# A change to a kernel

A Trainium2 kernel in raw Bass. Each change is traced through the code before it is run; then its result is given, and at the end why.

## The inputs

The reference program's inputs, by name, type and shape:

~~~text
x: float32 [4, 1024, 512]
ctx_1024: float32 [4, 1024, 512]
itok_BxS_8_8191: int32 [4, 1024]
itok_BxS2_1_8191: int32 [4, 1024]
mask_BxSxS2_if1: int32 [4, 1024, 1024]
g_xattn: float32 [1]
g_ffn: float32 [1]
L0_xattn_W_q: float32 [512, 512]
L0_xattn_W_k: float32 [512, 512]
L0_xattn_W_v: float32 [512, 512]
L0_xattn_W_o: float32 [512, 512]
L0_ffn_gamma_light: float32 [512]
L0_ffn_wq_light: float32 [512, 512]
L0_ffn_wkv_light: float32 [512, 1024]
L0_ffn_wo_light: float32 [512, 512]
L0_ffn_q_routing_token: float32 [512]
L0_ffn_kv_routing_token: float32 [512]
L0_ffn_gamma_heavy: float32 [512]
L0_ffn_wq_heavy: float32 [512, 512]
L0_ffn_wkv_heavy: float32 [1024, 512]
L0_ffn_wo_heavy: float32 [512, 512]
~~~

## The kernel

This version passes the check below. Parts that the changes do not touch are left out, as marked.

~~~python
from contextlib import ExitStack
import numpy as np
import concourse.bass as bass
from concourse import mybir
F32 = mybir.dt.float32
F16 = mybir.dt.float16
I32 = mybir.dt.int32
ALU = mybir.AluOpType
ACT = mybir.ActivationFunctionType
AX = mybir.AxisListType
P = 128
B, S, D = 4, 1024, 512
NT = S // P
KT = D // P
XH, XD = 16, D // 16
GH = P // XD
NG = XH // GH
FH, FD = 8, D // 8
HP = FH // 2
NQ = 512
# ... lines 21 to 31 left out
    def sb(self, name, shape, dt=F32):
        return self.ctx.enter_context(self.nc.sbuf_tensor(f"{self.phase}_{name}", shape, dt))
    def ps(self, name, shape, dt=F32):
        return self.ctx.enter_context(self.nc.psum_tensor(f"{self.phase}_{name}", shape, dt))
    def sem(self, name):
        return self.ctx.enter_context(self.nc.semaphore(f"{self.phase}_{name}"))
def prime(eng, *sems):
    for sem in sems:
        eng.sem_inc(sem, 1)
def after(eng, sem, count):
    eng.wait_ge(sem, count + 1)
def alone(eng, passed):
    eng.sem_inc(passed, 1)
class Chain:
    def __init__(self, eng, sem, base=0):
        self.eng, self.sem, self.base, self.n = eng, sem, base, 0
# ... lines 48 to 53 left out
def prepare_weights(nc, t, keep):
    with ExitStack() as ctx:
# ... lines 56 to 71 left out
        stored = m.sem("stored")
# ... lines 73 to 124 left out
        def _(act):
# ... lines 126 to 133 left out
            for n in range(N_TURN):
# ... lines 135 to 137 left out
                if which >= 4:
                    act.activation(dst, tp[:, n % 2].rearrange("p o c -> p (o c)"), ACT.Copy,
                                   scale=gam[:, 1, kt:kt + 1]).then_inc(copied, 1)
# ... lines 141 to 173 left out
def cross_attention(nc, t, keep, batches=B):
    with ExitStack() as ctx:
# ... lines 176 to 179 left out
        prob = m.sb("prob", [P, 3, S])
        prob_t = m.sb("prob_t", [P, 2, GH, NT, 2 * P])
        attn_t = m.sb("attn_t", [P, NG, S])
        w_qk = m.sb("w_qk", [P, 2, KT, P])
        w_v = m.sb("w_v", [P, KT, P])
        part = m.sb("part", [P, 2, S], F16)
        q_stack = m.sb("q_stack", [P, 2, GH, S], F16)
        k_stack = m.sb("k_stack", [P, 2, GH, S], F16)
        v_g = m.sb("v_g", [P, NT, P])
        neg_max = m.sb("neg_max", [P, NT * GH])
        row_sum = m.sb("row_sum", [P, NT * GH])
        den = m.sb("den", [P, 2, GH])
        inv = m.sb("inv", [P, 2, GH])
# ... lines 193 to 210 left out
        score_ps = m.ps("score_ps", [P, 2, S])
        turn_ps = m.ps("turn_ps", [P, 2, KT, P])
        attn_ps = m.ps("attn_ps", [P, 512])
        spare_ps = m.ps("spare_ps", [P, 512])
# ... lines 215 to 217 left out
        w_qk_in, w_v_in, w_o_in = m.sem("w_qk_in"), m.sem("w_v_in"), m.sem("w_o_in")
        dve_did, pool_did = m.sem("dve_did"), m.sem("pool_did")
        turned, turned_out = m.sem("turned"), m.sem("turned_out")
        qk_made, v_made = m.sem("qk_made"), m.sem("v_made")
        high_done, low_done, v_out = m.sem("high_done"), m.sem("low_done"), m.sem("v_out")
        scored, biased, exped = m.sem("scored"), m.sem("biased"), m.sem("exped")
        turn_a, turn_b, out_a, out_b = m.sem("turn_a"), m.sem("turn_b"), m.sem("out_a"), m.sem("out_b")
        den_made, inverted, widened = m.sem("den_made"), m.sem("inverted"), m.sem("widened")
        den_turned, den_out = m.sem("den_turned"), m.sem("den_out")
        attended, normed = m.sem("attended"), m.sem("normed")
        projected, x1_made = m.sem("projected"), m.sem("x1_made")
        passed = m.sem("passed")
        block = ctx.enter_context(nc.Block())
        STEPS = NT * GH
        ALL = NG * STEPS
        PER_PAIR = 2 * GH
        GP = STEPS // PER_PAIR
        PAIRS = ALL // PER_PAIR
        QK_PARTS = NG * 4
        V_PARTS = NG * 2
        LN_MARKS = 3 * NT + 1
        TO_END = LN_MARKS + 2 + 2 * NT
        TO_SQUARES = TO_END + LN_MARKS + NT + 1
        DVE_BATCH = TO_SQUARES + 2 * NT + 1 + NT
        POOL_BATCH = 3
        TURNS = 3 * NT
        WINDOWS = [("v", 0), ("v", 1), ("k", 0), ("k", 1), None, ("q", 0), ("q", 1), None]
        WINDOW_AT = (3, 6)
        ATTEND_AT = {1: (0, 3), 2: (3, 6), 5: (6, NT)}
        def window_of(n, stage):
            for w, at in enumerate(WINDOW_AT):
                first = n - stage
                if first >= 0 and first % PER_PAIR == at:
                    g, pair = divmod(first // PER_PAIR, GP)
                    kind = WINDOWS[2 * pair + w]
                    if kind and (kind[0] == "v" or g + 1 < NG):
                        return (g + (kind[0] != "v"), *kind)
            return None
        def qk_part(g, kind, c):
            return 4 * g + 2 * (kind == "q") + c
        @block.sync
        def _(sp):
            def load_qk(g):
                sp.dma_start(w_qk[:], t["xattn_wt"][g, 0:2].rearrange("i p k o -> p i k o")).then_inc(w_qk_in, 16)
# ... lines 262 to 268 stand in the diff
                    for j in range(GH):
                        which = r // 2 if kind == "k" else r % 2
                        stack = k_stack if kind == "k" else q_stack
                        sp.dma_start(stack[r * XD:(r + 1) * XD, g % 2, j, cols],
                                     part[j * XD:(j + 1) * XD, which, cols]
                                     ).then_inc(k_in if kind == "k" else q_in[c], 16)
            with sp.Fori(0, batches) as b:
                load_qk(0)
                load_v(0)
                sp.dma_start(cs, t["ctx_1024"][bass.ds(b, 1)].rearrange("a (t p) d -> p (a t) d", p=P)).then_inc(c_in, 16)
                sp.dma_start(xs, t["x"][bass.ds(b, 1)].rearrange("a (t p) d -> p (a t) d", p=P)).then_inc(x_in, 16)
                sp.dma_start(kpos_i, t["itok_BxS2_1_8191"][bass.ds(b, 1)].to_broadcast([P, S])).then_inc(pos_in, 16)
                sp.dma_start(pos_i[:], t["itok_BxS_8_8191"][bass.ds(b, 1)].rearrange("a (t p) -> p (a t)", p=P),
                             allow_slow_non_contiguous=True).then_inc(pos_in, 16)
                sp.dma_start(mask, t["mask_BxSxS2_if1"][bass.ds(b, 1)].rearrange("a (t p) s -> p (a t) s", p=P)
                             ).then_inc(mask_in, 16)
                stack_up(b, 0, "k", 1)
                stack_up(b, 0, "q", 0)
                stack_up(b, 0, "q", 1)
                for g in range(NG):
                    if g + 1 < NG:
                        sp.wait_ge(qk_made, b * QK_PARTS + 4 * g + 4)
                        load_qk(g + 1)
                        sp.wait_ge(v_made, b * V_PARTS + 2 * g + 2)
                        load_v(g + 1)
                        stack_up(b, g + 1, "k", 1)
                        stack_up(b, g + 1, "q", 0)
                        stack_up(b, g + 1, "q", 1)
                after(sp, attended, (b + 1) * PAIRS)
                sp.dma_start(xs, t["x"][bass.ds(b, 1)].rearrange("a (t p) d -> p (a t) d", p=P)).then_inc(x_again, 16)
                sp.dma_start(wo_t, t["xattn_wo_t"]).then_inc(w_o_in, 16)
                for i, n in enumerate(("L0_ffn_q_routing_token", "L0_ffn_kv_routing_token")):
                    sp.dma_start(tokens[:, i], t[n].rearrange("(a n) -> a n", a=1).to_broadcast([P, D])
                                 ).then_inc(w_o_in, 16)
                sp.wait_ge(dve_did, (b + 1) * DVE_BATCH)
                sp.dma_start(t["x1"][bass.ds(b, 1)].rearrange("a (t p) d -> p (a t) d", p=P), cs).then_inc(out_stored, 16)
                sp.dma_start(t["yn"][bass.ds(b, 1)].rearrange("a (t p) d -> p (a t) d", p=P), xs).then_inc(out_stored, 16)
                after(sp, turned_out, (b + 1) * TURNS)
                sp.dma_start(t["yn_t"][bass.ds(b, 1)].rearrange("a p k s -> p (a k) s"), xn_t[:]).then_inc(out_stored, 16)
                sp.wait_ge(out_stored, (b + 1) * 48)
                alone(sp, passed)
        @block.gpsimd
        def _(pool):
            prime(pool, widened)
            with pool.Fori(0, batches) as b:
                def power(slot, at):
                    pool.wait_ge(dve_did, b * DVE_BATCH + at)
# ... lines 316 to 318 left out
                for q in range(NG * NT):
                    pool.wait_ge(exped, b * ALL + (q + 1) * GH)
                    alone(pool, passed)
                    cols = q % NT * GH
                    nc.gpsimd.tensor_scalar(den[:, q % 2], row_sum[:, cols:cols + GH], 1.0, 1.0,
                                            ALU.add, ALU.mult).then_inc(den_made, 1)
                    after(pool, den_turned, b * NG * NT + max(q - 1, 0))
                    pool.wait_ge(inverted, b * NG * NT + q + 1)
                    alone(pool, passed)
                    nc.gpsimd.tensor_scalar(den_wide[:, q % 2],
                                            inv[:, q % 2].unsqueeze(2).to_broadcast([P, GH, XD]), 1.0, 1.0,
                                            ALU.mult, ALU.mult).then_inc(widened, 1)
# ... lines 331 to 333 left out
        def _(act):
            prime(act, turned_out, out_a, den_out)
            with act.Fori(0, batches) as b:
                def turn_out(first, dst):
                    for i in range(NT):
                        act.wait_ge(turned, b * TURNS + first + i + 1)
                        act.activation(dst[:, :, i * P:(i + 1) * P], turn_ps[:, i % 2], ACT.Copy).then_inc(turned_out, 1)
                def high(g, kind, c, src):
                    act.wait_ge(qk_made, b * QK_PARTS + qk_part(g, kind, c) + 1)
                    if kind == "q" and c == 0:
                        act.wait_ge(k_in, (b * NG + g + 1) * 256)
                    elif kind == "k" and c == 0:
                        if g:
                            for h in range(2):
                                act.wait_ge(q_in[h], (b * NG + g) * 256)
                        else:
                            after(act, scored, b * ALL)
                    act.activation(part[:, 0, c * 512:(c + 1) * 512], src, ACT.Copy).then_inc(high_done, 1)
                def expo(n):
                    after(act, biased, b * ALL + n + 1)
                    s = n % STEPS
                    act.activation(prob[:, n % 3], prob[:, n % 3], ACT.Exp, scale=-1.0, bias=neg_max[:, s:s + 1],
                                   accum_out=row_sum[:, s:s + 1]).then_inc(exped, 1)
                def inverse_out(pair):
                    after(act, den_turned, b * NG * NT + 2 * pair + 2)
                    after(act, normed, b * PAIRS + pair)
                    act.activation(den_t[:], spare_ps[:, 0:2 * P], ACT.Copy).then_inc(den_out, 1)
# ... lines 361 to 365 left out
                for n in range(ALL):
# ... lines 367 to 372 left out
                    half = n // GH % 2
# ... lines 374 to 388 left out
        def _(dve):
            prime(dve, normed, biased, x1_made, out_b, low_done)
            with dve.Fori(0, batches) as b:
# ... lines 392 to 405 left out
                def low(g, kind, c, src):
                    dve.wait_ge(high_done, b * QK_PARTS + qk_part(g, kind, c) + 1)
                    cols = slice(c * 512, (c + 1) * 512)
                    dve.tensor_tensor(part[:, 1, cols], src, part[:, 0, cols], ALU.subtract).then_inc(low_done, 1)
                def bias(n):
                    g, s = divmod(n, STEPS)
                    qt, j = divmod(s, GH)
# ... lines 413 to 416 left out
                    dve.tensor_tensor_reduce(out=prob[:, n % 3], in0=dist[:, qt], in1=score_ps[:, n % 2],
                                             scale=keep["slopes"][:, g * GH + j:g * GH + j + 1], scalar=3.0e38,
                                             op0=ALU.add, op1=ALU.min,
                                             accum_out=neg_max[:, s:s + 1]).then_inc(biased, 1)
                def invert(q):
                    dve.wait_ge(den_made, b * NG * NT + q + 1)
                    after(dve, widened, b * NG * NT + max(q - 1, 0))
                    dve.reciprocal(inv[:, q % 2], den[:, q % 2]).then_inc(inverted, 1)
                def norm(pair):
                    g, at = divmod(pair, GP)
                    after(dve, attended, b * PAIRS + pair + 1)
                    after(dve, den_out, b * PAIRS + pair + 1)
                    dve.tensor_tensor(attn_t[:, g, at * 2 * P:(at + 1) * 2 * P], attn_ps[:, 0:2 * P], den_t[:],
                                      ALU.mult).then_inc(normed, 1)
# ... lines 431 to 502 left out
                def project(g, kind, c, out, k):
                    w, src = (1, ctx_t) if kind == "k" else (0, xn_t)
                    ins = pe.matmul(out, w_qk[:, w, k], src[:, k, c * 512:(c + 1) * 512], start=k == 0, stop=k == KT - 1)
                    if k == KT - 1:
                        ins.then_inc(qk_made, 1)
                def fill(w, stage):
                    g, kind, c = w
                    if stage == 0:
                        if kind == "v":
                            after(pe, low_done, b * QK_PARTS + 4 * g + 4)
                            pe.wait_ge(w_v_in, (b * NG + g + 1) * 16)
                            if c:
                                pe.wait_ge(v_out, b * V_PARTS + 2 * g + 1)
                        else:
                            pe.wait_ge(v_out, b * V_PARTS + 2 * g)
                            after(pe, low_done, b * QK_PARTS + qk_part(g, kind, c))
                            pe.wait_ge(w_qk_in, (b * NG + g + 1) * 16)
                        after(pe, den_out, b * PAIRS + done_pairs[0])
                    if kind == "v":
                        for i in range(2):
                            i += 2 * stage
                            for k in range(KT):
                                ins = pe.matmul(spare_ps[:, i * P:(i + 1) * P], ctx_t[:, k, (4 * c + i) * P:(4 * c + i + 1) * P],
                                                w_v[:, k], start=k == 0, stop=k == KT - 1)
                        if stage:
                            ins.then_inc(v_made, 1)
                    else:
                        for k in range(2):
                            project(g, kind, c, spare_ps[:], 2 * stage + k)
                def score(n):
                    g, s = divmod(n, STEPS)
                    qt, j = divmod(s, GH)
                    if n >= 2:
                        after(pe, biased, b * ALL + n - 1)
                    if s == 0:
                        pe.wait_ge(k_in, (b * NG + g + 1) * 256)
                        pe.wait_ge(q_in[0], (b * NG + g + 1) * 256)
                    if s == STEPS // 2:
                        pe.wait_ge(q_in[1], (b * NG + g + 1) * 256)
                    for c in range(2):
                        ins = pe.matmul(score_ps[:, n % 2, c * 512:(c + 1) * 512], q_stack[:, g % 2, j, qt * P:(qt + 1) * P],
                                        k_stack[:, g % 2, j, c * 512:(c + 1) * 512], start=True, stop=True)
                    ins.then_inc(scored, 1)
# ... lines 546 to 551 left out
                def attend(pair, first, last):
                    if first == 0:
                        after(pe, out_a, b * ALL + (pair + 1) * PER_PAIR)
                        after(pe, out_b, b * ALL + (pair + 1) * PER_PAIR)
                        after(pe, normed, b * PAIRS + pair)
                        if pair % GP == 0:
                            pe.wait_ge(v_out, b * V_PARTS + (pair // GP) * 2 + 2)
                    for k in range(first, last):
                        for j in range(GH):
                            ins = pe.matmul(attn_ps[j * XD:(j + 1) * XD, 0:2 * P], v_g[:, k, j * XD:(j + 1) * XD],
                                            prob_t[:, pair % 2, j, k], start=k == 0, stop=k == NT - 1)
                    if last == NT:
                        ins.then_inc(attended, 1)
# ... lines 565 to 627 left out
        y_t = m.sb("y_t", [P, 2, KT, D])
# ... lines 629 to 631 left out
        prob = m.sb("prob", [P, 2, 2, HP, P])
        prob_t = m.sb("prob_t", [P, 2, 2, HP, P])
        attn_t = m.sb("attn_t", [P, 2, HP, P])
        top = m.sb("top", [P, 2, FH])
        total = m.sb("total", [P, 2, FH])
        inv = m.sb("inv", [P, 2, FH])
        score_ps = m.ps("score_ps", [P, 2, HP, P])
        turn_ps = m.ps("turn_ps", [P, 2, HP, P])
        attn_ps = m.ps("attn_ps", [P, HP, P])
        proj_ps = m.ps("proj_ps", [P, 2, D])
        w_in, stored, passed = m.sem("w_in"), m.sem("stored"), m.sem("passed")
        y_in = [m.sem(f"y_in{half}") for half in range(2)]
        x_in = [m.sem(f"x_in{half}") for half in range(2)]
        projected, proj_out = m.sem("projected"), m.sem("proj_out")
        scored, topped, shifted, exped = m.sem("scored"), m.sem("topped"), m.sem("shifted"), m.sem("exped")
        summed, inverted, scaled = m.sem("summed"), m.sem("inverted"), m.sem("scaled")
        turned, turned_out, attended, attn_out = m.sem("turned"), m.sem("turned_out"), m.sem("attended"), m.sem("attn_out")
# ... lines 649 to 787 left out
def route(nc, t, keep):
    with ExitStack() as ctx:
        m = Memory(nc, ctx, "r")
        G = 2 * B
# ... lines 792 to 802 left out
        score = m.sb("score", [P, G, NT])
# ... lines 804 to 811 left out
        rows = m.sb("rows", [P, 2, NT, D])
        sum_ps = m.ps("sum_ps", [P, 512])
        turn_ps = m.ps("turn_ps", [P, 512])
        dve_did, act_did, pe_did, pool_did = m.sem("dve_did"), m.sem("act_did"), m.sem("pe_did"), m.sem("pool_did")
        exped, summed, added, logged = m.sem("exped"), m.sem("summed"), m.sem("added"), m.sem("logged")
        step_did = m.sem("step_did")
        score_out, scores_in, rows_in, scattered = m.sem("score_out"), m.sem("scores_in"), [m.sem(f"rows_in{b}") for b in range(B)], [m.sem(f"scattered{b}") for b in range(B)]
        shifted, renewed, scored, ranked = m.sem("shifted"), m.sem("renewed"), m.sem("scored"), m.sem("ranked")
# ... lines 820 to 892 left out
        def _(act):
            with act.Fori(0, N) as i:
                act.wait_ge(step_did, i * 4 + 3)
                act.activation(e[:], x[:], ACT.Exp).then_inc(exped, 1)
# ... lines 897 to 899 left out
            act.activation(score[:], x[:], ACT.Exp).then_inc(scored, 1)
        @block.tensor
        def _(pe):
            with pe.Fori(0, N) as i:
                pe.wait_ge(summed, i + 1)
                pe.matmul(sum_ps[:, 0:G], keep["ones"][:], part_sum[:], start=True, stop=True).then_inc(added, 1)
            pe.wait_ge(scored, 1)
            pe.transpose(turn_ps[0:B * NT, 0:P], score[:, 0:B].rearrange("p b t -> p (b t)"), keep["ident"][:]
                         ).then_inc(pe_did, 1)
        @block.gpsimd
        def _(pool):
            pool.wait_ge(dve_did, 6)
            nc.gpsimd.partition_all_reduce(s_max[:], part_max[:], P, bass.bass_isa.ReduceOp.max).then_inc(pool_did, 1)
            pool.wait_ge(ranked, 1)
            for b in range(B):
                pool.wait_ge(rows_in[b], 16)
                for i in range(NT):
                    nc.gpsimd.indirect_dma_start(
                        t["q_rows"], bass.IndirectOffsetOnAxis(keep["place"][:, b, i:i + 1], 0),
                        rows[:, b % 2, i], None, bounds_check=B * NQ - 1, oob_is_err=False).then_inc(scattered[b], 16)
            for b in range(B):
                pool.wait_ge(scattered[b], 16 * NT)
        @block.sync
        def _(sp):
            for b in range(2):
                sp.dma_start(rows[:, b], t["yn"][b].rearrange("(t p) d -> p t d", p=P)).then_inc(rows_in[b], 16)
            sp.wait_ge(dve_did, 12)
            sp.dma_start(t["scores"], score_rows[:]).then_inc(score_out, 16)
            sp.wait_ge(score_out, 16)
            sp.dma_start(all_scores[:], t["scores"].unsqueeze(0).to_broadcast([P, B * NT, P])).then_inc(scores_in, 16)
            for b in range(2, B):
                sp.wait_ge(scattered[b - 2], 16 * NT)
                sp.dma_start(rows[:, b % 2], t["yn"][b].rearrange("(t p) d -> p t d", p=P)).then_inc(rows_in[b], 16)
def heavy_attention(nc, t, keep):
    with ExitStack() as ctx:
        m = Memory(nc, ctx, "h")
        QT = NQ // P
# ... lines 937 to 1002 stand in the diff
                sp.wait_ge(stored, (b + 1) * 16)
                alone(sp, passed)
        @block.gpsimd
# ... lines 1006 to 1114 stand in the diff
                    for k in range(KT):
                        ins = pe.transpose(turn_ps[:, i % 2, k], q_rows[:, i, k * P:(k + 1) * P], keep["ident"][:])
                    ins.then_inc(rows_turned, 1)
# ... lines 1118 to 1189 stand in the diff
                    for k in range(HP):
                        ins = pe.matmul(score_ps[:, i % 2, 0:D], attn_t[:, k, i * P:(i + 1) * P], w_o[:, k],
                                        start=k == 0, stop=k == HP - 1)
                    ins.then_inc(projected, 1)
def combine(nc, t, keep):
    with ExitStack() as ctx:
        m = Memory(nc, ctx, "c")
        mid = m.sb("mid", [P, B, NT, D])
        routed = m.sb("routed", [P, B, NT, D])
        mid_in = [m.sem(f"mid_in{b}") for b in range(B)]
        cleared = m.sem("cleared")
        gathered = [m.sem(f"gathered{b}") for b in range(B)]
        added, stored = m.sem("added"), m.sem("stored")
        block = ctx.enter_context(nc.Block())
        @block.sync
        def _(sp):
            for b in range(B):
                sp.dma_start(mid[:, b], t["mid"][b].rearrange("(t p) d -> p t d", p=P)).then_inc(mid_in[b], 16)
            for b in range(B):
                sp.wait_ge(added, (b + 1) * NT)
                sp.dma_start(t["out"][b].rearrange("(t p) d -> p t d", p=P), mid[:, b]).then_inc(stored, 16)
            sp.wait_ge(stored, B * 16)
        @block.gpsimd
        def _(pool):
            for b in range(B):
                pool.wait_ge(cleared, b + 1)
                for i in range(NT):
                    nc.gpsimd.indirect_dma_start(
                        routed[:, b, i], None, t["h_rows"], bass.IndirectOffsetOnAxis(keep["place"][:, b, i:i + 1], 0),
                        bounds_check=B * NQ - 1, oob_is_err=False).then_inc(gathered[b], 16)
        @block.vector
        def _(dve):
            for b in range(B):
                dve.memset(routed[:, b], 0.0).then_inc(cleared, 1)
            for b in range(B):
                dve.wait_ge(mid_in[b], 16)
                dve.wait_ge(gathered[b], 16 * NT)
                for i in range(NT):
                    dve.scalar_tensor_tensor(mid[:, b, i], routed[:, b, i], keep["q_gate"][:, b, i:i + 1], mid[:, b, i],
                                             ALU.mult, ALU.add).then_inc(added, 1)
def build(nc, t, phases=9):
    def scratch(name, shape, dt=F32):
        t[name] = nc.dram_tensor(name, shape, dt, kind="Internal").ap()
# ... lines 1233 to 1245 left out
        keep = {
            "ident": m.sb("ident", [P, P]), "ones": m.sb("ones", [P, P]),
            "before": m.sb("before", [P, P]), "after": m.sb("after", [P, P]),
            "minus_half": m.sb("minus_half", [P, NT]), "slopes": m.sb("slopes", [P, XH]),
            "gates": m.sb("gates", [P, 2]), "route_s": m.sb("route_s", [P, 2, B, NT]),
            "factor": m.sb("factor", [P, 2, B, NT]), "q_gate": m.sb("q_gate", [P, B, NT]),
# ... lines 1252 to 1281 left out
~~~

## The check

Each version is built for the chip and then run in the instruction-level simulator with its race detector on. The run must end, and the outputs must be finite and agree with the reference within bounds. A version can fail by a data race, a semaphore race, a deadlock, NaN or inf, wrong values, a read of memory that it has not written, or a refusal by the build. The simulator fills memory that was never written with NaN and refuses most reads of bytes that still belong to an earlier tile.

## Change 1, to the kernel above

~~~diff
--- before.py
+++ after.py
@@ -262,7 +262,6 @@
             def load_v(g):
                 sp.dma_start(w_v[:], t["xattn_wt"][g, 2]).then_inc(w_v_in, 16)
             def stack_up(b, g, kind, c):
-                sp.wait_ge(high_done, b * QK_PARTS + qk_part(g, kind, c) + 1)
                 after(sp, low_done, b * QK_PARTS + qk_part(g, kind, c) + 1)
                 cols = slice(0, S) if kind == "k" else slice(c * 512, (c + 1) * 512)
                 for r in range(4):
@@ -937,66 +936,84 @@
         y_t = m.sb("y_t", [P, KT, S])
         q_rows = m.sb("q_rows", [P, QT, D])
         xq_t = m.sb("xq_t", [P, KT, NQ])
-        wg = m.sb("wg", [P, 3, KT, P])
+        w_qk = m.sb("w_qk", [P, 2, KT, P])
+        w_v = m.sb("w_v", [P, KT, P])
         w_o = m.sb("w_o", [P, KT, D])
         part = m.sb("part", [P, 2, NQ + S], F16)
-        q_stack = m.sb("q_stack", [P, 2, NQ], F16)
-        k_stack = m.sb("k_stack", [P, 2, 2, S], F16)
+        q_stack = m.sb("q_stack", [P, 2, 2, NQ], F16)
+        k_stack = m.sb("k_stack", [P, 2, 2, 2, S], F16)
         v_g = m.sb("v_g", [P, NT, P])
         factor_b = m.sb("factor_b", [P, NT])
         prob = m.sb("prob", [P, 3, S])
-        prob_t = m.sb("prob_t", [P, 2, 2, NT, 2 * P])
+        prob_t = m.sb("prob_t", [P, 2, 2, NT, NQ])
         attn_t = m.sb("attn_t", [P, HP, NQ])
-        neg_max = m.sb("neg_max", [P, QT * 2])
-        row_sum = m.sb("row_sum", [P, QT * 2])
-        inv = m.sb("inv", [P, QT, 2])
-        inv_wide = m.sb("inv_wide", [P, 2, 2, FD])
-        inv_t = m.sb("inv_t", [P, 2 * P])
+        neg_max = m.sb("neg_max", [P, 2, QT * 2])
+        row_sum = m.sb("row_sum", [P, 2, QT * 2])
+        inv = m.sb("inv", [P, QT * 2])
+        inv_wide = m.sb("inv_wide", [P, QT * 2, FD])
+        inv_t = m.sb("inv_t", [P, NQ])
         out_rows = m.sb("out_rows", [P, QT, D])
         score_ps = m.ps("score_ps", [P, 2, S])
         turn_ps = m.ps("turn_ps", [P, 2, 4, P])
-        attn_ps = m.ps("attn_ps", [P, 512])
-        inv_ps = m.ps("inv_ps", [P, 512])
-        y_in, rows_in, w_in, wo_in, stack_in, stored = (m.sem(n) for n in
-                                                        ("y_in", "rows_in", "w_in", "wo_in", "stack_in", "stored"))
+        attn_ps = m.ps("attn_ps", [P, NQ])
+        spare_ps = m.ps("spare_ps", [P, 512])
+        y_in, rows_in, w_qk_in, w_v_in, wo_in, stored = (m.sem(n) for n in
+                                                         ("y_in", "rows_in", "w_qk_in", "w_v_in", "wo_in", "stored"))
+        stack_in = m.sem("stack_in")
         rows_turned, rows_turned_out, factor_set = m.sem("rows_turned"), m.sem("rows_turned_out"), m.sem("factor_set")
         made, v_made, high_done, low_done, v_out = (m.sem(n) for n in ("made", "v_made", "high_done", "low_done", "v_out"))
         scored, topped, exped = m.sem("scored"), m.sem("topped"), m.sem("exped")
         turn_a, turn_b, out_a, out_b = m.sem("turn_a"), m.sem("turn_b"), m.sem("out_a"), m.sem("out_b")
         inverted, widened, inv_turned, inv_out = (m.sem(n) for n in ("inverted", "widened", "inv_turned", "inv_out"))
+        attended, normed, projected, proj_out = (m.sem(n) for n in ("attended", "normed", "projected", "proj_out"))
         passed = m.sem("passed")
-        attended, normed, projected, proj_out = (m.sem(n) for n in ("attended", "normed", "projected", "proj_out"))
         block = ctx.enter_context(nc.Block())
-        STEPS, PAIRS, PER_PAIR = QT * 2, QT // 2, 4
-        STACK = 2 * (2 + 4) * 16
+        STEPS = QT * 2
+        ALL = HP * STEPS
+        STACK = 2 * (2 + 2) * 16
+        PARTS = 3 * HP
+        FILLS = {0: ("qk", 0), 1: ("qk", 1), 2: ("qk", 2), 3: ("inverse", 0), 5: ("v", 0), 6: ("v", 1)}
+        ATTEND_AT = {0: (0, 2), 1: (2, 4), 2: (4, 6), 3: (6, NT)}
+        def fill_of(n):
+            g, s = divmod(n, STEPS)
+            if n < 0 or s not in FILLS:
+                return None
+            kind, c = FILLS[s]
+            g += {"qk": 1, "inverse": -1, "v": 0}[kind]
+            return (kind, g, c) if 0 <= g < HP else None
         @block.sync
         def _(sp):
+            def load_qk(g):
+                sp.dma_start(w_qk[:], t["heavy_wt"][g, 0:2].rearrange("i p k o -> p i k o")).then_inc(w_qk_in, 16)
+            def load_v(g):
+                sp.dma_start(w_v[:], t["heavy_wt"][g, 2]).then_inc(w_v_in, 16)
+            def stack_up(b, g):
+                after(sp, low_done, b * PARTS + 3 * g + 1)
+                for h in range(2):
+                    rows = slice(h * FD, (h + 1) * FD)
+                    for half in range(2):
+                        sp.dma_start(q_stack[half * FD:(half + 1) * FD, g % 2, h], part[rows, half, 0:NQ]
+                                     ).then_inc(stack_in, 16)
+                after(sp, low_done, b * PARTS + 3 * g + 3)
+                for h in range(2):
+                    rows = slice(h * FD, (h + 1) * FD)
+                    for r in range(2):
+                        sp.dma_start(k_stack[r * FD:(r + 1) * FD, g % 2, :, h], part[rows, :, NQ:]
+                                     ).then_inc(stack_in, 16)
             sp.dma_start(w_o[:], t["L0_ffn_wo_heavy"].rearrange("(k p) o -> p k o", p=P)).then_inc(wo_in, 16)
             with sp.Fori(0, B) as b:
-                after(sp, v_made, b * HP * NT)
-                alone(sp, passed)
-                after(sp, rows_turned, b * QT)
                 sp.dma_start(q_rows[:], t["q_rows"].rearrange("(b t p) d -> b p t d", b=B, p=P)[bass.ds(b, 1)]
                              .rearrange("a p t d -> p (a t) d")).then_inc(rows_in, 16)
+                load_qk(0)
                 sp.dma_start(y_t[:], t["yn_t"][bass.ds(b, 1)].rearrange("a p k s -> p (a k) s")).then_inc(y_in, 16)
-                with sp.Fori(0, HP) as g:
-                    it = b * HP + g
-                    after(sp, v_made, it * NT)
-                    alone(sp, passed)
-                    after(sp, made, it * 3)
-                    sp.dma_start(wg[:], t["heavy_wt"][bass.ds(g, 1)].rearrange("a i p k o -> p (a i) k o")
-                                 ).then_inc(w_in, 16)
-                    after(sp, scored, it * STEPS)
-                    alone(sp, passed)
-                    sp.wait_ge(low_done, it * 3 + 3)
-                    sp.wait_ge(high_done, it * 3 + 3)
-                    for h in range(2):
-                        rows = slice(h * FD, (h + 1) * FD)
-                        for half in range(2):
-                            sp.dma_start(q_stack[half * FD:(half + 1) * FD, h], part[rows, half, 0:NQ]).then_inc(stack_in, 16)
-                            for r in range(2):
-                                sp.dma_start(k_stack[r * FD:(r + 1) * FD, half, h], part[rows, half, NQ:]
-                                             ).then_inc(stack_in, 16)
+                load_v(0)
+                stack_up(b, 0)
+                for g in range(HP - 1):
+                    sp.wait_ge(made, b * PARTS + 3 * g + 3)
+                    load_qk(g + 1)
+                    stack_up(b, g + 1)
+                    sp.wait_ge(v_made, (b * HP + g + 1) * 2)
+                    load_v(g + 1)
                 after(sp, proj_out, (b + 1) * QT)
                 sp.dma_start(t["h_rows"].rearrange("(b t p) d -> b p t d", b=B, p=P)[bass.ds(b, 1)]
                              .rearrange("a p t d -> p (a t) d"), out_rows[:]).then_inc(stored, 16)
@@ -1006,109 +1023,175 @@
         def _(pool):
             prime(pool, widened)
             with pool.Fori(0, B * HP) as it:
-                for qt in range(QT):
-                    pool.wait_ge(inverted, it * QT + qt + 1)
-                    after(pool, inv_turned, it * QT + max(qt - 1, 0))
-                    alone(pool, passed)
-                    nc.gpsimd.tensor_scalar(inv_wide[:, qt % 2], inv[:, qt].unsqueeze(2).to_broadcast([P, 2, FD]),
-                                            1.0, 1.0, ALU.mult, ALU.mult).then_inc(widened, 1)
+                pool.wait_ge(inverted, it + 1)
+                after(pool, inv_turned, it)
+                alone(pool, passed)
+                nc.gpsimd.tensor_scalar(inv_wide[:], inv[:].unsqueeze(2).to_broadcast([P, QT * 2, FD]),
+                                        1.0, 1.0, ALU.mult, ALU.mult).then_inc(widened, 1)
         @block.scalar
         def _(act):
             prime(act, exped, out_a, inv_out, proj_out)
             with act.Fori(0, B) as b:
+                def high(g, n, src):
+                    act.wait_ge(made, b * PARTS + 3 * g + n + 1)
+                    if n == 0 and g:
+                        act.wait_ge(stack_in, (b * HP + g) * STACK)
+                    elif n == 0:
+                        after(act, scored, b * ALL)
+                    act.activation(part[:, 0, n * 512:(n + 1) * 512], src, ACT.Copy).then_inc(high_done, 1)
+                def expo(n):
+                    g, s = divmod(n, STEPS)
+                    act.wait_ge(topped, b * ALL + n + 1)
+                    if n >= 3:
+                        act.wait_ge(turn_b, b * ALL + n - 2)
+                    act.activation(prob[:, n % 3], score_ps[:, n % 2], ACT.Exp, scale=-1.0, bias=neg_max[:, g % 2, s:s + 1],
+                                   accum_out=row_sum[:, g % 2, s:s + 1]).then_inc(exped, 1)
+                def inverse_out(g):
+                    after(act, inv_turned, b * HP + g + 1)
+                    after(act, normed, b * HP + g)
+                    act.activation(inv_t[:], spare_ps[:], ACT.Copy).then_inc(inv_out, 1)
                 for i in range(QT):
-                    after(act, rows_turned, b * QT + i + 1)
+                    act.wait_ge(rows_turned, b * QT + i + 1)
                     act.activation(xq_t[:, :, i * P:(i + 1) * P], turn_ps[:, i % 2], ACT.Copy).then_inc(rows_turned_out, 1)
-                with act.Fori(0, HP) as g:
-                    it = b * HP + g
-                    after(act, scored, it * STEPS)
-                    for n in range(3):
-                        after(act, made, it * 3 + n + 1)
-                        act.activation(part[:, 0, n * 512:(n + 1) * 512], score_ps[:, n // 2, n % 2 * 512:n % 2 * 512 + 512],
-                                       ACT.Copy).then_inc(high_done, 1)
-                    def expo(s):
-                        act.wait_ge(topped, it * STEPS + s + 1)
-                        if s >= 3:
-                            act.wait_ge(turn_b, it * STEPS + s - 2)
-                        act.activation(prob[:, s % 3], score_ps[:, s % 2], ACT.Exp, scale=-1.0, bias=neg_max[:, s:s + 1],
-                                       accum_out=row_sum[:, s:s + 1]).then_inc(exped, 1)
-                    def inverse_out(pair):
-                        after(act, inv_turned, it * QT + 2 * pair + 2)
-                        after(act, normed, it * PAIRS + pair)
-                        act.activation(inv_t[:], inv_ps[:, 0:2 * P], ACT.Copy).then_inc(inv_out, 1)
-                    expo(0)
-                    for s in range(STEPS):
-                        pair, at = divmod(s, PER_PAIR)
-                        if s + 1 < STEPS:
-                            expo(s + 1)
-                        if at == 0:
-                            after(act, attended, it * PAIRS)
-                        act.wait_ge(turn_a, it * STEPS + s + 1)
-                        act.activation(prob_t[:, pair % 2, s % 2, 0:4, at // 2 * P:at // 2 * P + P], turn_ps[:, 0],
-                                       ACT.Copy).then_inc(out_a, 1)
-                        if at == 2 and pair:
-                            inverse_out(pair - 1)
-                    inverse_out(PAIRS - 1)
+                for n in range(3):
+                    high(0, n, score_ps[:, n // 2, n % 2 * 512:n % 2 * 512 + 512])
+                expo(0)
+                for n in range(ALL):
+                    g, s = divmod(n, STEPS)
+                    if n + 1 < ALL:
+                        expo(n + 1)
+                    if s == 0:
+                        after(act, attended, b * HP + max(g - 1, 0))
+                    act.wait_ge(turn_a, b * ALL + n + 1)
+                    act.activation(prob_t[:, g % 2, n % 2, 0:4, s // 2 * P:s // 2 * P + P], turn_ps[:, 0],
+                                   ACT.Copy).then_inc(out_a, 1)
+                    f = fill_of(n - 1)
+                    if f and f[0] == "qk":
+                        high(f[1], f[2], spare_ps[:])
+                    elif f and f[0] == "inverse":
+                        inverse_out(f[1])
+                inverse_out(HP - 1)
                 for i in range(QT):
                     act.wait_ge(projected, b * QT + i + 1)
                     act.activation(out_rows[:, i], score_ps[:, i % 2, 0:D], ACT.Copy).then_inc(proj_out, 1)
         @block.vector
         def _(dve):
-            prime(dve, v_out, out_b, normed)
+            prime(dve, v_out, out_b, normed, low_done)
             with dve.Fori(0, B) as b:
+                def low(g, n, src):
+                    dve.wait_ge(high_done, b * PARTS + 3 * g + n + 1)
+                    cols = slice(n * 512, (n + 1) * 512)
+                    dve.tensor_tensor(part[:, 1, cols], src, part[:, 0, cols], ALU.subtract).then_inc(low_done, 1)
+                def least(n):
+                    g, s = divmod(n, STEPS)
+                    after(dve, scored, b * ALL + n + 1)
+                    dve.tensor_reduce(neg_max[:, g % 2, s:s + 1], score_ps[:, n % 2], axis=AX.X, op=ALU.min
+                                      ).then_inc(topped, 1)
+                def invert(g):
+                    after(dve, exped, b * ALL + (g + 1) * STEPS)
+                    after(dve, widened, b * HP + g)
+                    dve.reciprocal(inv[:], row_sum[:, g % 2]).then_inc(inverted, 1)
+                def norm(g):
+                    after(dve, attended, b * HP + g + 1)
+                    after(dve, inv_out, b * HP + g + 1)
+                    dve.tensor_tensor(attn_t[:, g], attn_ps[:], inv_t[:], ALU.mult).then_inc(normed, 1)
                 after(dve, v_out, b * HP * 2)
                 dve.tensor_copy(factor_b[:].unsqueeze(1), keep["factor"][:, 1, bass.ds(b, 1)]).then_inc(factor_set, 1)
+                for n in range(3):
+                    low(0, n, score_ps[:, n // 2, n % 2 * 512:n % 2 * 512 + 512])
                 dve.wait_ge(factor_set, b + 1)
-                alone(dve, passed)
-                with dve.Fori(0, HP) as g:
-                    it = b * HP + g
-                    for n in range(3):
-                        dve.wait_ge(high_done, it * 3 + n + 1)
-                        dve.tensor_tensor(part[:, 1, n * 512:(n + 1) * 512], score_ps[:, n // 2, n % 2 * 512:n % 2 * 512 + 512],
-                                          part[:, 0, n * 512:(n + 1) * 512], ALU.subtract).then_inc(low_done, 1)
-                    after(dve, attended, it * PAIRS)
-                    for c in range(2):
-                        after(dve, v_made, it * NT + 4 * c + 4)
-                        dve.tensor_tensor(v_g[:, 4 * c:4 * c + 4], turn_ps[:, c],
+                least(0)
+                least(1)
+                for n in range(ALL):
+                    g, s = divmod(n, STEPS)
+                    if n + 2 < ALL:
+                        least(n + 2)
+                    if s == 0:
+                        after(dve, attended, b * HP + max(g - 1, 0))
+                    dve.wait_ge(turn_b, b * ALL + n + 1)
+                    dve.tensor_copy(prob_t[:, g % 2, n % 2, 4:8, s // 2 * P:s // 2 * P + P], turn_ps[:, 1]
+                                    ).then_inc(out_b, 1)
+                    if s == 0 and g:
+                        invert(g - 1)
+                    f = fill_of(n - 1)
+                    if f and f[0] == "qk":
+                        low(f[1], f[2], spare_ps[:])
+                    elif f and f[0] == "inverse":
+                        norm(f[1])
+                    elif f:
+                        c = f[2]
+                        dve.wait_ge(v_made, b * HP * 2 + 2 * g + c + 1)
+                        after(dve, attended, b * HP + g)
+                        dve.tensor_tensor(v_g[:, 4 * c:4 * c + 4], spare_ps[:].rearrange("p (i o) -> p i o", o=P),
                                           factor_b[:, 4 * c:4 * c + 4].unsqueeze(2).to_broadcast([P, 4, P]),
                                           ALU.mult).then_inc(v_out, 1)
-                    def least(s):
-                        after(dve, scored, it * STEPS + s + 1)
-                        dve.tensor_reduce(neg_max[:, s:s + 1], score_ps[:, s % 2], axis=AX.X, op=ALU.min).then_inc(topped, 1)
-                    def invert(qt):
-                        after(dve, exped, it * STEPS + 2 * qt + 2)
-                        dve.reciprocal(inv[:, qt], row_sum[:, 2 * qt:2 * qt + 2]).then_inc(inverted, 1)
-                    def norm(pair):
-                        after(dve, attended, it * PAIRS + pair + 1)
-                        after(dve, inv_out, it * PAIRS + pair + 1)
-                        dve.tensor_tensor(attn_t[:, bass.ds(g, 1), pair * 2 * P:(pair + 1) * 2 * P],
-                                          attn_ps[:, 0:2 * P].unsqueeze(1), inv_t[:].unsqueeze(1),
-                                          ALU.mult).then_inc(normed, 1)
-                    after(dve, widened, it * QT)
-                    least(0)
-                    least(1)
-                    for s in range(STEPS):
-                        pair, at = divmod(s, PER_PAIR)
-                        if at == 0:
-                            after(dve, attended, it * PAIRS)
-                        dve.wait_ge(turn_b, it * STEPS + s + 1)
-                        dve.tensor_copy(prob_t[:, pair % 2, s % 2, 4:8, at // 2 * P:at // 2 * P + P], turn_ps[:, 1]
-                                        ).then_inc(out_b, 1)
-                        if s + 2 < STEPS:
-                            least(s + 2)
-                        if s and s % 2 == 0:
-                            invert(s // 2 - 1)
-                        if at == 3 and pair:
-                            norm(pair - 1)
-                    invert(QT - 1)
-                    norm(PAIRS - 1)
+                invert(HP - 1)
+                norm(HP - 1)
         @block.tensor
         def _(pe):
-            prime(pe, v_made, made, rows_turned, scored, inv_turned, attended)
+            prime(pe, scored, inv_turned, attended)
             with pe.Fori(0, B) as b:
+                def project(g, n, out):
+                    w, src = (0, xq_t[:]) if n == 0 else (1, y_t[:, :, (n - 1) * 512:n * 512])
+                    for k in range(KT):
+                        ins = pe.matmul(out, w_qk[:, w, k], src[:, k], start=k == 0, stop=k == KT - 1)
+                    ins.then_inc(made, 1)
+                def emptied(f):
+                    kind, g, c = f
+                    if kind == "qk":
+                        after(pe, low_done, b * PARTS + 3 * g + c + 1)
+                    elif kind == "v":
+                        after(pe, v_out, b * HP * 2 + 2 * g + c + 1)
+                    else:
+                        after(pe, inv_out, b * HP + g + 1)
+                def fill(f):
+                    kind, g, c = f
+                    if kind == "qk":
+                        pe.wait_ge(w_qk_in, (b * HP + g + 1) * 16)
+                        project(g, c, spare_ps[:])
+                    elif kind == "v":
+                        pe.wait_ge(w_v_in, (b * HP + g + 1) * 16)
+                        for i in range(4):
+                            for k in range(KT):
+                                ins = pe.matmul(spare_ps[:, i * P:(i + 1) * P],
+                                                y_t[:, k, (4 * c + i) * P:(4 * c + i + 1) * P], w_v[:, k],
+                                                start=k == 0, stop=k == KT - 1)
+                        ins.then_inc(v_made, 1)
+                    else:
+                        after(pe, widened, b * HP + g + 1)
+                        for q in range(QT):
+                            ins = pe.transpose(spare_ps[:, q * P:(q + 1) * P],
+                                               inv_wide[:, 2 * q:2 * q + 2].rearrange("p h d -> p (h d)"), keep["ident"][:])
+                        ins.then_inc(inv_turned, 1)
+                def score(n):
+                    g, s = divmod(n, STEPS)
+                    qt, h = divmod(s, 2)
+                    if n >= 2:
+                        after(pe, exped, b * ALL + n - 1)
+                    if s == 0:
+                        pe.wait_ge(stack_in, (b * HP + g + 1) * STACK)
+                    for c in range(2):
+                        for half in range(2):
+                            ins = pe.matmul(score_ps[:, n % 2, c * 512:(c + 1) * 512],
+                                            q_stack[:, g % 2, h, qt * P:(qt + 1) * P],
+                                            k_stack[:, g % 2, half, h, c * 512:(c + 1) * 512],
+                                            start=half == 0, stop=half == 1)
+                    ins.then_inc(scored, 1)
+                def attend(g, first, last):
+                    if first == 0:
+                        after(pe, out_a, b * ALL + (g + 1) * STEPS)
+                        after(pe, out_b, b * ALL + (g + 1) * STEPS)
+                        after(pe, normed, b * HP + g)
+                        after(pe, v_out, b * HP * 2 + 2 * g + 2)
+                    for k in range(first, last):
+                        for h in range(2):
+                            ins = pe.matmul(attn_ps[h * FD:(h + 1) * FD], v_g[:, k, h * FD:(h + 1) * FD],
+                                            prob_t[:, g % 2, h, k], start=k == 0, stop=k == NT - 1)
+                    if last == NT:
+                        ins.then_inc(attended, 1)
                 pe.wait_ge(rows_in, (b + 1) * 16)
-                after(pe, out_a, b * HP * STEPS)
-                after(pe, out_b, b * HP * STEPS)
+                after(pe, out_a, b * ALL)
+                after(pe, out_b, b * ALL)
                 for i in range(QT):
                     if i >= 2:
                         pe.wait_ge(rows_turned_out, b * QT + i - 1)
@@ -1118,72 +1201,39 @@
                 pe.wait_ge(y_in, (b + 1) * 16)
                 pe.wait_ge(rows_turned_out, (b + 1) * QT)
                 after(pe, proj_out, b * QT)
-                alone(pe, passed)
-                with pe.Fori(0, HP) as g:
-                    it = b * HP + g
-                    pe.wait_ge(w_in, (it + 1) * 16)
-                    after(pe, exped, it * STEPS)
-                    for n in range(3):
-                        w, src = (0, xq_t[:]) if n == 0 else (1, y_t[:, :, (n - 1) * 512:n * 512])
-                        for k in range(KT):
-                            ins = pe.matmul(score_ps[:, n // 2, n % 2 * 512:n % 2 * 512 + 512], wg[:, w, k], src[:, k],
-                                            start=k == 0, stop=k == KT - 1)
-                        ins.then_inc(made, 1)
-                    after(pe, out_a, it * STEPS)
-                    after(pe, out_b, it * STEPS)
-                    for i in range(NT):
-                        for k in range(KT):
-                            ins = pe.matmul(turn_ps[:, i // 4, i % 4], y_t[:, k, i * P:(i + 1) * P], wg[:, 2, k],
-                                            start=k == 0, stop=k == KT - 1)
-                        ins.then_inc(v_made, 1)
-                    pe.wait_ge(stack_in, (it + 1) * STACK)
-                    pe.wait_ge(low_done, it * 3 + 3)
-                    after(pe, v_out, it * 2 + 2)
-                    def score(s):
-                        qt, h = divmod(s, 2)
-                        if s >= 2:
-                            after(pe, exped, it * STEPS + s - 1)
-                        for c in range(2):
-                            for half in range(2):
-                                ins = pe.matmul(score_ps[:, s % 2, c * 512:(c + 1) * 512], q_stack[:, h, qt * P:(qt + 1) * P],
-                                                k_stack[:, half, h, c * 512:(c + 1) * 512], start=half == 0, stop=half == 1)
-                        ins.then_inc(scored, 1)
-                    def turn_inverse(qt):
-                        after(pe, widened, it * QT + qt + 1)
-                        after(pe, inv_out, it * PAIRS + qt // 2)
-                        pe.transpose(inv_ps[:, (qt % 2) * P:(qt % 2 + 1) * P],
-                                     inv_wide[:, qt % 2].rearrange("p h d -> p (h d)"), keep["ident"][:]
-                                     ).then_inc(inv_turned, 1)
-                    def attend(pair):
-                        after(pe, out_a, it * STEPS + (pair + 1) * PER_PAIR)
-                        after(pe, out_b, it * STEPS + (pair + 1) * PER_PAIR)
-                        after(pe, normed, it * PAIRS + pair)
-                        for k in range(NT):
-                            for h in range(2):
-                                ins = pe.matmul(attn_ps[h * FD:(h + 1) * FD, 0:2 * P], v_g[:, k, h * FD:(h + 1) * FD],
-                                                prob_t[:, pair % 2, h, k], start=k == 0, stop=k == NT - 1)
-                        ins.then_inc(attended, 1)
-                    score(0)
-                    score(1)
-                    for s in range(STEPS):
-                        after(pe, exped, it * STEPS + s + 1)
-                        for h, (sem, out) in enumerate(((turn_a, out_a), (turn_b, out_b))):
-                            after(pe, out, it * STEPS + s)
-                            for k in range(4):
-                                ins = pe.transpose(turn_ps[:, h, k], prob[:, s % 3, (4 * h + k) * P:(4 * h + k + 1) * P],
-                                                   keep["ident"][:])
-                            ins.then_inc(sem, 1)
-                        if s + 2 < STEPS:
-                            score(s + 2)
-                        if s > 2 and s % 2 == 1:
-                            turn_inverse(s // 2 - 1)
-                        if s % PER_PAIR == 0 and s:
-                            attend(s // PER_PAIR - 1)
-                    turn_inverse(QT - 1)
-                    attend(PAIRS - 1)
+                pe.wait_ge(w_qk_in, (b * HP + 1) * 16)
+                for n in range(3):
+                    project(0, n, score_ps[:, n // 2, n % 2 * 512:n % 2 * 512 + 512])
+                after(pe, low_done, b * PARTS + 3)
+                after(pe, inv_out, b * HP)
+                score(0)
+                score(1)
+                last = None
+                for n in range(ALL):
+                    g, s = divmod(n, STEPS)
+                    if n + 2 < ALL:
+                        score(n + 2)
+                    after(pe, exped, b * ALL + n + 1)
+                    for h, (sem, out) in enumerate(((turn_a, out_a), (turn_b, out_b))):
+                        after(pe, out, b * ALL + n)
+                        for k in range(4):
+                            ins = pe.transpose(turn_ps[:, h, k], prob[:, n % 3, (4 * h + k) * P:(4 * h + k + 1) * P],
+                                               keep["ident"][:])
+                        ins.then_inc(sem, 1)
+                    if g and s in ATTEND_AT:
+                        attend(g - 1, *ATTEND_AT[s])
+                    f = fill_of(n)
+                    if f:
+                        if last:
+                            emptied(last)
+                        fill(f)
+                        last = f
+                emptied(last)
+                attend(HP - 1, 0, NT)
+                fill(("inverse", HP - 1, 0))
                 pe.wait_ge(wo_in, 16)
-                after(pe, normed, (b + 1) * HP * PAIRS)
-                after(pe, exped, (b + 1) * HP * STEPS)
+                after(pe, normed, (b + 1) * HP)
+                after(pe, exped, (b + 1) * ALL)
                 for i in range(QT):
                     if i >= 2:
                         after(pe, proj_out, b * QT + i - 1)
~~~

### Trace

1. The hunks, in order.
- Cross `stack_up`: `sp.wait_ge(high_done, ...)` removed before the DMAs that read `part`.
- Heavy allocations: `wg` becomes `w_qk` and `w_v`; `q_stack`, `k_stack`, `neg_max`, `row_sum` gain a slot axis; `prob_t` widens to NQ; `inv`, `inv_wide`, `inv_t` cover a whole group; `inv_ps` becomes `spare_ps`.
- Constants: STEPS=8, ALL=32, STACK=128, PARTS=12, plus `FILLS`, `ATTEND_AT`, `fill_of`.
- SP: group loop unrolled, separate weight loads, `stack_up`.
- Pool: one widen per group.
- ACT, DVE, PE: head groups pipelined, the DVE and PE primes changed.

2. Cross hunk. Does SP still know that `part[:, 0]` is written? It waits `low_done` at part+1 plus the prime. `low` begins with `dve.wait_ge(high_done, ... + 1)` and its instruction increments `low_done`, so low's completion implies high's. The order is carried transitively, and no other increment can satisfy the count. Closed.

3. Space. Bytes per partition: y_t 16384, q_rows 8192, xq_t 8192, w_qk 4096, w_v 2048, w_o 8192, part 6144, q_stack 4096, k_stack 16384, v_g 4096, prob 12288, prob_t 65536, attn_t 8192, inv_wide 2048, inv_t 2048, out_rows 8192, small ones about 200. That is about 176 KB (decimal), against 208 KiB usable by the Trainium skill's SBUF page; the visible `keep` tensors add a few KB. PSUM: 4 banks of score, 2 of turn, attn 1, spare 1, making 8. It fits.

4. Primes. `made`, `v_made`, `rows_turned` lose their prime. Their waits are now `wait_ge(made, ...+n+1)`, `wait_ge(v_made, ...+c+1)`, `act.wait_ge(rows_turned, ...)`, all unprimed. `low_done` gains one, and SP and PE use `after` on it. `scored`, `attended`, `inv_turned`, `exped`, `out_a`, `out_b`, `inv_out`, `proj_out`, `v_out`, `normed`, `widened` are primed and waited with `after`. `topped`, `turn_a`, `turn_b`, `inverted`, `high_done` are unprimed and waited with `wait_ge`. Consistent.

5. Stacks. Each group has 4 q DMAs and 4 k DMAs, 8·16 = 128 = STACK. The k destination is [64, 2, 1024], matching `part[rows, :, NQ:]`. Can group g+1's increments satisfy group g's wait? The g+1 DMAs need `low_done`, hence `high(g+1, 0)`, which waits `stack_in >= (b*HP+g+1)*STACK`. So they cannot. Group 0 of the next batch waits `after(act, scored, b*ALL)`, and those scores waited on the last stacks.
Slot reuse: stack g+1 overwrites the slot of g-1. `project(g+1, 0)` is issued at n=8g, after score 8g-1 (issued at n=8g-3). The Trainium skill's TensorE page states that matmuls complete in program order, so `made`, then high and low, follow those reads. Closed.

6. Weights. `load_qk(g+1)` waits for `made` 3g+3, the last project of g. `load_v(g+1)` waits for `v_made` 2(g+1). Both weight DMA semaphores have at most one load outstanding before PE consumes it. At a batch change SP has passed `proj_out` and `stored`, so y_t, q_rows and w_qk are free. Group 0's first reads wait `w_qk_in`, `y_in` and `rows_turned_out`. Closed.

7. Scores and prob. Projections into `score_ps` wait `after(pe, proj_out, b*QT)`; `score(0)` follows `low_done` 3, which includes the high reads. `score(n)` waits for n-1 exps, so expo(n-2) and the least before it are done. `expo(n)` reuses prob slot n%3 after `turn_b` n-2, transposes of n-3 finished. For n<3 in a later batch, `topped` follows new scores that sit behind the old transposes on PE. `neg_max` and `row_sum` slots alternate; expo(8(g+2)) needs a least issued on DVE after invert(g), which runs at iteration 8(g+1). Closed.

8. `prob_t`. At n=8, slot 1 is written under `attended` b*HP+0, meaning all earlier batches' attends. At n=16, slot 0 needs group 0's attend, which ended at n=11. At n=24, group 1's, ended at 19. `attend(g-1)` reads the other slot than the copies of group g. Its 512 columns are filled by s//2 = 0..3 and h = n%2. Its first part waits for 8g copies on both engines. Closed.

9. `attn_ps`. Two accumulation groups for h=0 and h=1 stay open in one bank from s=0 to s=3. Does one `start` clear the other? Outputs are partitions 0..63 and 64..127, and the Trainium skill's PSUM page puts a zero region per bank and quadrant, with quadrants of one bank independent. Transposes, scores and fills between them go to other banks. `normed` orders the next group's overwrite. Closed.

10. `spare_ps`, sequence for group 1: qk(2,0..2) at s=0..2, inverse(0) at 3, v(1,0), v(1,1) at 5, 6. Before each, `emptied(last)` waits: qk by `low_done` (itself behind high), v by `v_out`, inverse by `inv_out`. For group 0, `last` is qk(1,2) before v(0,0). For group 3 there is no qk, so inverse(2) follows v(2,1), waiting for 6 `v_out`. After the loop the last is v(3,1), 8. The last inverse is guarded next batch by `after(pe, inv_out, b*HP)`. The v groups in the bank run one after another, so a later start clears bits that are no longer needed. Closed.

11. Deadlock: the tightest cycle is at s=3 to s=5. PE at s=3 awaits low(g+1,2), performed at DVE iteration s=3, after `least(n+2)` and the copy of n, both of which PE issued earlier in iteration s=3. ACT's high there follows expo(n+1), whose least was at DVE iteration n-1. The inverse fill awaits `widened`, from Pool after invert at s=0; Pool's `inv_turned` count is that of the previous group. ACT `inverse_out` and DVE `norm` come at iteration s=4; attend's last part was issued at s=3. PE at s=5 awaits `inv_out`, already reachable. Score 8(g+1) at s=6 awaits stacks whose last low was at s=3; SP reaches that `stack_up` before its `v_made` wait for s=6. After the loop: emptied, attend(3), inverse(3), with invert(3) independently runnable on DVE. No cycle.

12. `v_g`. DVE writes v for group g at s=6, 7 after `after(dve, attended, b*HP + g)`, the attends of groups below g, done at s=3. `attend(g)` waits 2g+2. `factor_b` is written, then read on DVE after `wait_ge(factor_set, b + 1)`. Closed.

13. Inverse shapes. `inv` [P,8] broadcasts to [P,8,64]; the slice of two heads is a 128-column transpose, and four of these fill 512 columns with rows h·64+d, matching `attn_ps`. `inv_t` is rewritten after `normed`. `inv` is rewritten after `widened` of the previous group. Pool touches SBUF only; each DVE op has at most one PSUM input.

14. Removed `alone` calls. The DVE and PE ones stood before inner `Fori` loops that are gone; ordinary instructions now follow those waits. How the builder attaches several waits is left out, but four waits before a matmul also occur in the printed cross `attend`.

15. Weighing. No fault was met in ordering, counts, shapes or space. The riskiest new access is `prob_t[:, g % 2, ...]` rewritten under a delayed attend; `after(act, attended, b * HP + max(g - 1, 0))` and its DVE twin close it. The remaining risk is in unseen builder and detector behaviour. A pass is forecast.

Verdict before the run: it passes the check (chance of passing: 86 in 100).

### Result

The version passed the check.

## Why change 1 passed

A near version failed with a data race:

~~~text
RaceCondition: Single-core race (core 0)
READ(h_part) without proper synchronization with prior op WRITE(h_part) which is DVE instruction #2961, but this READ is only synchronized with DVE instructions through #2960. The current op is SDMA packets on HWDGE queue of SP (qSPDynamicHW) engines 0,1,2,3,4,5,6,7,8,9,10,11,12,13,14,15 (#933 on engine 0).
Prior Instruction I-9018 : DVE TensorTensor wait:S[h_high_done]>=R[DVE_tmp_9015] out=[dt.float16@h_part_set+2560:[[3072, 128], [1, 512]]] in=[dt.float32@h_score_ps_set+1024:[[2048, 128], [1, 512]], dt.float16@h_part_set+1024:[[3072, 128], [1, 512]]] op=AluOpType.subtract  update:S[h_low_done]++1
[cut]
~~~

From that version to this one (the hunks that bear on the fault; one other is left out):

~~~diff
--- before.py
+++ after.py
@@ -263,5 +263,4 @@
                 sp.dma_start(w_v[:], t["xattn_wt"][g, 2]).then_inc(w_v_in, 16)
             def stack_up(b, g, kind, c):
-                sp.wait_ge(high_done, b * QK_PARTS + qk_part(g, kind, c) + 1)
                 after(sp, low_done, b * QK_PARTS + qk_part(g, kind, c) + 1)
                 cols = slice(0, S) if kind == "k" else slice(c * 512, (c + 1) * 512)
@@ -990,6 +989,5 @@
                 sp.dma_start(w_v[:], t["heavy_wt"][g, 2]).then_inc(w_v_in, 16)
             def stack_up(b, g):
-                sp.wait_ge(high_done, b * PARTS + 3 * g + 3)
-                sp.wait_ge(low_done, b * PARTS + 3 * g + 3)
+                after(sp, low_done, b * PARTS + 3 * g + 1)
                 for h in range(2):
                     rows = slice(h * FD, (h + 1) * FD)
@@ -997,7 +995,10 @@
                         sp.dma_start(q_stack[half * FD:(half + 1) * FD, g % 2, h], part[rows, half, 0:NQ]
                                      ).then_inc(stack_in, 16)
-                        for r in range(2):
-                            sp.dma_start(k_stack[r * FD:(r + 1) * FD, g % 2, half, h], part[rows, half, NQ:]
-                                         ).then_inc(stack_in, 16)
+                after(sp, low_done, b * PARTS + 3 * g + 3)
+                for h in range(2):
+                    rows = slice(h * FD, (h + 1) * FD)
+                    for r in range(2):
+                        sp.dma_start(k_stack[r * FD:(r + 1) * FD, g % 2, :, h], part[rows, :, NQ:]
+                                     ).then_inc(stack_in, 16)
             sp.dma_start(w_o[:], t["L0_ffn_wo_heavy"].rearrange("(k p) o -> p k o", p=P)).then_inc(wo_in, 16)
             with sp.Fori(0, B) as b:
@@ -1011,8 +1012,7 @@
                     sp.wait_ge(made, b * PARTS + 3 * g + 3)
                     load_qk(g + 1)
+                    stack_up(b, g + 1)
                     sp.wait_ge(v_made, (b * HP + g + 1) * 2)
                     load_v(g + 1)
-                    stack_up(b, g + 1)
-                sp.wait_ge(v_made, (b + 1) * HP * 2)
                 after(sp, proj_out, (b + 1) * QT)
                 sp.dma_start(t["h_rows"].rearrange("(b t p) d -> b p t d", b=B, p=P)[bass.ds(b, 1)]
~~~

The easiest place to break was the wait in front of the stack DMAs. `prime(dve, v_out, out_b, normed, low_done)` adds one to `low_done` before any `low` runs, so a count of k finished subtractions must be awaited as k + 1. `after` does this by `eng.wait_ge(sem, count + 1)`.

The near version used a plain `sp.wait_ge(low_done, b * PARTS + 3 * g + 3)`. With the prime, two finished subtractions satisfied it. The message shows that: the read is covered through DVE #2960, but not #2961. #2961 writes `part` from element 2560 = 1536 + 1024, which is `part[:, 1, 1024:1536]`, the third `low`. The q reads stop at column 512, so the reader is likely a k DMA with `half` 1. The `high_done` wait did not help, because it covers only `part[:, 0]`.

Now the q DMAs follow `after(sp, low_done, b * PARTS + 3 * g + 1)` and the k DMAs follow `after(sp, low_done, b * PARTS + 3 * g + 3)`. The off-by-one rule comes from the code; the race comes from the message. Dropping `high_done` is sound because each `low` waits for its `high`.

`stack_up` now also precedes the `v_made` wait. In the old order, `score(8)` at n = 6 would need stacks held behind `v_made` 2, whose fill comes later in that iteration: a deadlock by the printed PE order. The near version had the old order, but its run reports only the race.

The trace in hindsight. The forecast was right. Step 4 decided it: it paired the new `low_done` prime with `after` on SP and PE, the very pairing the near version lacked. Step 2 closed the cross change by the `high_done` to `low_done` chain, and step 11 noticed that SP reaches `stack_up` before its `v_made` wait. Recounted: STACK 128, arrays of 176128 bytes, 8 PSUM banks, attends ending at n = 11 and 19, and `v_out` counts 6 and 8 all hold. Step 14 rested on left-out builder behaviour about attaching several waits; the pass settles that for the build and simulator, not for a chip.

To carry over. When a semaphore gains a prime, check that every wait on it, on every engine including the DMA issuer, counts the extra one, and that a dropped wait is implied by the one kept. When waits on one queue are reordered, check that the work held back does not feed the event awaited.
